# First full version of the fused graph-attention, residual and layer-norm kernel: hand-synchronised five-engine pipeline over eight batches

A Trainium2 kernel in raw Bass, reviewed for correctness before it was run.

## The reference

~~~python
import numpy as np
import jax
import jax.numpy as jnp
def _softmax(x, axis=-1):
    return jax.nn.softmax(x, axis=axis)
def _gelu(x):
    return jax.nn.gelu(x, approximate=True)
def _silu(x):
    return jax.nn.silu(x)
def _sigmoid(x):
    return jax.nn.sigmoid(x)
def _layernorm(x, axis=-1, eps=1e-5):
    m = jnp.mean(x, axis=axis, keepdims=True)
    v = jnp.var(x, axis=axis, keepdims=True)
    return (x - m) / jnp.sqrt(v + eps)
def _scatter_add(tgt, idx, src, axis=0):
    return tgt.at[idx].add(src)
def _segment_sum(src, seg, n):
    return jax.ops.segment_sum(src, seg, n)
kernel_name = 'mk_adj_resnorm_d1_adj_512_8ec49c'
def setup_inputs(seed: int = 0):
    np.random.seed(seed)
    _w = jnp.asarray
    def _rec_inputs():
        import jax
        import jax.numpy as jnp
        _gk = jax.random.key(seed)
        x = -0.0002928 + 1 * jax.random.normal(jax.random.fold_in(_gk, 1), (8, 2048, 512), jnp.float32)
        _a = jax.random.bernoulli(jax.random.fold_in(_gk, 2), 0.00390625, (8, 2048, 2048))
        adj = _a.astype(jnp.int32)
        return x, adj
    x, adj = _rec_inputs()
    def _L0_gnn_setup():
        import jax, jax.numpy as jnp
        import numpy as np
        ALPHA = 0.2
        def _leaky(x):
            return jnp.where(x >= 0, x, ALPHA * x)
        key = jax.random.key(seed)
        k1, k2, k3, k4 = jax.random.split(key, 4)
        B, N, F_in, F_out = (4, 2048, 512, 512)
        h = jax.random.normal(k1, (B, N, F_in), dtype=jnp.float32)
        W = jax.random.normal(k2, (F_in, F_out), dtype=jnp.float32) * 0.05
        a = jax.random.normal(k3, (2 * F_out, 1), dtype=jnp.float32) * 0.05
        adj = jax.random.randint(k4, (B, N, N), 0, 2, dtype=jnp.int32)
        return {'h': h, 'W': W, 'a': a, 'adj': adj}
    _L0_gnn_all = _L0_gnn_setup()
    _L0_gnn_in = {k: v for k, v in _L0_gnn_all.items() if k in ('W', 'a', )}
    del _L0_gnn_all
    return {
        "x": x,
        "adj": adj,
        "L0_gnn_W": _L0_gnn_in["W"],
        "L0_gnn_a": _L0_gnn_in["a"],
    }
def reference(x, adj, L0_gnn_W, L0_gnn_a):
    import jax
    import jax.numpy as jnp
    def _L0_gnn_ref(h, W, a, adj):
        import jax, jax.numpy as jnp
        import numpy as np
        ALPHA = 0.2
        def _leaky(x):
            return jnp.where(x >= 0, x, ALPHA * x)
        F_out = W.shape[1]
        Wh = jnp.matmul(h, W)
        Wh_sg = jax.lax.stop_gradient(Wh)
        a1 = a[:F_out, 0]
        a2 = a[F_out:, 0]
        s_i = Wh_sg @ a1
        s_j = Wh_sg @ a2
        e = _leaky(s_i[:, :, None] + s_j[:, None, :])
        e = jnp.where(adj > 0, e, jnp.float32(-9000000000000000.0))
        attention = jax.nn.softmax(e, axis=1)
        h_prime = jnp.einsum('bij,bjf->bif', attention, Wh)
        return _leaky(h_prime)
    x = _layernorm(x + _L0_gnn_ref(x, L0_gnn_W, L0_gnn_a, adj), axis=-1)
    return x
_drawn_inputs = setup_inputs
def setup_inputs(seed=0):
    import zlib
    import numpy as np
    out = dict(_drawn_inputs(seed))
    spreads = {}
    factors = {}
    for name, (base, spread) in spreads.items():
        noise = np.random.default_rng([zlib.crc32(name.encode()), seed]).standard_normal(out[name].shape)
        drawn = base * np.exp(spread * noise) if base else spread * noise
        out[name] = jnp.asarray(drawn.astype(out[name].dtype))
    for name, factor in factors.items():
        out[name] = (out[name] * factor).astype(out[name].dtype)
    return out
~~~

## The kernel

A first version; none has passed the check yet.

The kernel computes masked column-softmax graph attention, adds the residual and layer-normalises, with all five engines software-pipelined by hand-placed semaphores. Scores come from per-row sums `x·(W a)`. The projection and the attention product run as three fp16 hi/lo matmuls, to stay near fp32 accuracy. While one batch is accumulated, the row sums, score row and scale of the next batch are prepared, and `switch` brings them in. A prologue, a register loop over the batches and an unrolled last batch share one `step` function per engine.

~~~python
import concourse.bass as bass
from concourse import mybir
from contextlib import ExitStack
def graph_attention_resnorm(nc, x, adj, w, a, out):
    f32, f16, bf16, i32 = mybir.dt.float32, mybir.dt.float16, mybir.dt.bfloat16, mybir.dt.int32
    ALU, ACT, AX = mybir.AluOpType, mybir.ActivationFunctionType, mybir.AxisListType
    P = 128
    B, N, D = x.shape
    KT = D // P
    STEPS = N // P
    GT = 4
    GROUPS = STEPS // GT
    IT = STEPS // GT
    PAIR = 2
    CHUNKS = 4
    CR = STEPS // CHUNKS
    CS = CHUNKS // PAIR
    XS = 2
    RING = 4
    ALPHA = 0.2
    EPS = 1e-5
    MASKED = -float(2 ** 53)
    SHIFT = 10.0
    TOP = float(2 ** 14)
    TINY = 1e-30
    CAST, TURN, SCORE, SPLIT = 8, 6, 5, 4
    x_rows = x.rearrange("b (t p) d -> b t p d", p=P)
    out_rows = out.rearrange("b (t p) d -> b p t d", p=P)
    adj_rows = adj.rearrange("b (t p) j -> b p t j", p=P)
    w_rows = w.rearrange("(t p) f -> p t f", p=P)
    a_rows = a.rearrange("(s f) o -> s (f o)", s=2)
    ctx = ExitStack()
    with ctx:
        def sb(name, shape, dt=f32):
            return ctx.enter_context(nc.sbuf_tensor(name, shape, dt))
        def pb(name, shape, dt=f32):
            return ctx.enter_context(nc.psum_tensor(name, shape, dt))
        def sem(name):
            return ctx.enter_context(nc.semaphore(name))
        adj_sb = sb("adj_sb", [P, RING, CR, PAIR * P], i32)
        mask = sb("mask", [P, 2, STEPS, PAIR * P], bf16)
        score = sb("score", [P, 2, N])
        prob_hi = sb("prob_hi", [P, 2 * GT, N], f16)
        prob_lo = sb("prob_lo", [P, 2 * GT, N], f16)
        val_hi = sb("val_hi", [P, 2 * GT, D], f16)
        val_lo = sb("val_lo", [P, 2 * GT, D], f16)
        acc = sb("acc", [P, STEPS, D])
        x_sb = sb("x_sb", [P, 2, D])
        xstat = sb("xstat", [P, 2, D])
        xres = sb("xres", [P, 2, D])
        xt_hi = sb("xt_hi", [P, 2, KT * P], f16)
        xt_lo = sb("xt_lo", [P, 2, KT * P], f16)
        w_hi = sb("w_hi", [P, KT, D], f16)
        w_lo = sb("w_lo", [P, KT, D], f16)
        wa = sb("wa", [P, 2, D])
        si = sb("si", [P, N])
        si_next = sb("si_next", [P, N])
        diag = sb("diag", [P, GT, P])
        ident = sb("ident", [P, P])
        ident_b = sb("ident_b", [P, P], bf16)
        ones = sb("ones", [P, P])
        junk_d = sb("junk_d", [P, D], bf16)
        junk_a = sb("junk_a", [P, D], bf16)
        s1 = sb("s1", [P, STEPS])
        s2_next = sb("s2_next", [P, STEPS])
        s2 = sb("s2", [P, STEPS])
        l1 = sb("l1", [P, STEPS])
        small = sb("small", [P, 16])
        l1max, xmax, xinv, xscale_next, unscale_next = (small[:, c:c + 1] for c in range(5))
        xscale, unscale_cur, unscale = (small[:, c:c + 1] for c in range(5, 8))
        wmax, wtop, winv, wscale, wunit = (small[:, c:c + 1] for c in range(8, 13))
        peak = sb("peak", [P, 2])
        lpeak = sb("lpeak", [P, 2])
        negm = sb("negm", [P, 2])
        colsum = sb("colsum", [P, 2])
        inv = sb("inv", [P, 2])
        wacol = sb("wacol", [P, 2 * KT])
        bn = sb("bn", [P, IT, 6])
        mv = sb("mv", [P, IT, 2])
        vareps = sb("vareps", [P, IT])
        rstd = sb("rstd", [P, IT])
        half = sb("half", [P, IT])
        w_sb = acc[:, 0:KT, :]
        w_scaled = acc[:, KT:2 * KT, :]
        a_sb = acc[:, 2 * KT:2 * KT + 2, :]
        turned = pb("turned", [P, N], bf16)
        proj = pb("proj", [P, D])
        aux = pb("aux", [P, D])
        main = [pb(f"main{k}", [P, D]) for k in range(IT)]
        start_in = sem("start_in")
        adj_in = [sem(f"adj_in{k}") for k in range(RING)]
        x_in = [sem(f"x_in{k}") for k in range(2)]
        xstat_in = [sem(f"xstat_in{k}") for k in range(2)]
        xres_in = [sem(f"xres_in{k}") for k in range(2)]
        stored = [sem(f"stored{k}") for k in range(GT)]
        const_made = sem("const_made")
        setup_vec = sem("setup_vec")
        setup_act = sem("setup_act")
        setup_pe = sem("setup_pe")
        cast_done = sem("cast_done")
        turn_done = sem("turn_done")
        score_done = sem("score_done")
        leaky_done = sem("leaky_done")
        negm_done = sem("negm_done")
        exp_done = sem("exp_done")
        phi_done = sem("phi_done")
        plo_done = sem("plo_done")
        inv_done = sem("inv_done")
        xt_done = sem("xt_done")
        xhi_done = sem("xhi_done")
        xlo_done = sem("xlo_done")
        proj_done = sem("proj_done")
        vhi_done = sem("vhi_done")
        vlo_done = sem("vlo_done")
        main_done = sem("main_done")
        freed_act = sem("freed_act")
        freed_vec = sem("freed_vec")
        hleaky_done = sem("hleaky_done")
        resid_done = sem("resid_done")
        bn_part = sem("bn_part")
        bn_done = sem("bn_done")
        rstd_part = sem("rstd_part")
        rstd_done = sem("rstd_done")
        norm_done = sem("norm_done")
        sums_vec = sem("sums_vec")
        sums_act = sem("sums_act")
        diag_done = sem("diag_done")
        spread_done = sem("spread_done")
        spread_read = sem("spread_read")
        scale_part = sem("scale_part")
        scale_done = sem("scale_done")
        switched = sem("switched")
        block = ctx.enter_context(nc.Block())
        def wait(eng, s, b, per_batch, count):
            v = b * per_batch + count
            if not isinstance(v, int) or v > 0:
                eng.wait_ge(s, v)
        def part(eng):
            eng.wait_ge(const_made, 5)
        def real(b, l, ahead):
            return not isinstance(b, int) or 0 <= STEPS * b + l + ahead < STEPS * B
        def run(eng, step):
            for l in range(STEPS - CAST - 1, STEPS):
                step(-1, l)
            with eng.Fori(0, B - 1) as b:
                for l in range(STEPS):
                    step(b, l)
            for l in range(STEPS):
                step(B - 1, l)
        def place(b, l):
            return b + l // STEPS, l % STEPS
        @block.sync
        def _(sp):
            sp.dma_start(w_sb, w_rows).then_inc(start_in, 16)
            sp.dma_start(a_sb, a_rows.rearrange("s (o f) -> o s f", o=1).to_broadcast([P, 2, D])).then_inc(start_in, 16)
            def load_stat(b, t):
                wait(sp, sums_vec, b, STEPS, t - 1)
                wait(sp, sums_act, b, STEPS, t - 1)
                part(sp)
                sp.dma_start(xstat[:, t % 2, :], x_rows[b, t, :, :]).then_inc(xstat_in[t % 2], 16)
            def step(b, l):
                if b != B - 1 if isinstance(b, int) else True:
                    if not isinstance(b, int) and l < STEPS // XS or (isinstance(b, int) and b >= 0 and l < STEPS // XS):
                        for t in range(XS * l, XS * l + XS):
                            load_stat(b + 1, t)
                if real(b, l, CAST + 1):
                    pb_, pt = place(b, l + CAST + 1)
                    for c in range(CS):
                        k = CS * pt + c
                        r, ck = pt // PAIR, CS * (pt % PAIR) + c
                        wait(sp, cast_done, pb_, CS * STEPS, k - RING + 1)
                        part(sp)
                        sp.dma_start(
                            adj_sb[:, k % RING, :, :],
                            adj_rows[pb_, :, CR * ck:CR * ck + CR, r * PAIR * P:(r + 1) * PAIR * P],
                        ).then_inc(adj_in[k % RING], 16)
                if real(b, l, TURN):
                    pb_, pt = place(b, l + TURN)
                    wait(sp, xt_done, pb_, STEPS, pt - 1)
                    part(sp)
                    sp.dma_start(x_sb[:, pt % 2, :], x_rows[pb_, pt, :, :]).then_inc(x_in[pt % 2], 16)
                if isinstance(b, int) and b < 0:
                    return
                if l >= STEPS - GT:
                    t = l - (STEPS - GT)
                    for it in range(IT * t, IT * t + IT):
                        wait(sp, resid_done, b, STEPS, max(it - 1, 0))
                        part(sp)
                        sp.dma_start(xres[:, it % 2, :], x_rows[b, it, :, :]).then_inc(xres_in[it % 2], 16)
                    if t:
                        store(b, t - 1)
                    if t == GT - 1:
                        store(b, t)
            def store(b, t):
                wait(sp, norm_done, b, STEPS, IT * t + IT)
                part(sp)
                sp.dma_start(out_rows[b, :, IT * t:IT * t + IT, :], acc[:, IT * t:IT * t + IT, :]).then_inc(stored[t], 16)
            for t in range(STEPS):
                load_stat(0, t)
            run(sp, step)
            for t in range(GT):
                sp.wait_ge(stored[t], 16 * B)
        @block.gpsimd
        def _(pool):
            nc.gpsimd.memset(ident[:, :], 0.0).then_inc(const_made, 1)
            nc.gpsimd.memset(ones[:, :], 1.0).then_inc(const_made, 1)
            nc.gpsimd.memset(half[:, :], -0.5).then_inc(const_made, 1)
            pool.wait_ge(const_made, 3)
            nc.gpsimd.affine_select(out=ident[:, :], in_=ident[:, :], compare_op=ALU.not_equal, fill=1.0,
                                    base=0, pattern=[[-1, P]], channel_multiplier=1).then_inc(const_made, 1)
            pool.wait_ge(const_made, 4)
            nc.gpsimd.tensor_copy(ident_b[:, :], ident[:, :]).then_inc(const_made, 1)
            def step(b, l):
                if real(b, l, CAST):
                    pb_, pt = place(b, l + CAST)
                    r = pt // PAIR
                    wait(pool, turn_done, pb_, STEPS, PAIR * (r - 1))
                    for c in range(CS):
                        k = CS * pt + c
                        ck = CS * (pt % PAIR) + c
                        wait(pool, adj_in[k % RING], pb_, 16 * CS * STEPS // RING, 16 * (k // RING + 1))
                        part(pool)
                        nc.gpsimd.tensor_scalar(mask[:, r % 2, CR * ck:CR * ck + CR, :], adj_sb[:, k % RING, :, :],
                                                0.0, MASKED, ALU.is_le, ALU.mult).then_inc(cast_done, 1)
                if isinstance(b, int) and b < 0:
                    return
                if l >= STEPS - GT:
                    t = l - (STEPS - GT)
                    if t:
                        deviations(b, t - 1)
                    for it in range(IT * t, IT * t + IT):
                        wait(pool, hleaky_done, b, STEPS, it + 1)
                        wait(pool, xres_in[it % 2], b, 16 * STEPS // 2, 16 * (it // 2 + 1))
                        nc.gpsimd.tensor_tensor(acc[:, it, :], acc[:, it, :], xres[:, it % 2, :], ALU.add).then_inc(resid_done, 1)
                    if t == GT - 1:
                        deviations(b, t)
            def deviations(b, t):
                wait(pool, bn_done, b, GT, t + 1)
                part(pool)
                nc.gpsimd.tensor_scalar(vareps[:, :], mv[:, :, 1], EPS, None, ALU.add).then_inc(rstd_part, 1)
                wait(pool, rstd_part, b, GT, t + 1)
                wait(pool, norm_done, b, STEPS, IT * t)
                nc.gpsimd.tensor_tensor(rstd[:, :], vareps[:, :], half[:, :], ALU.pow).then_inc(rstd_done, 1)
            run(pool, step)
        @block.scalar
        def _(act):
            act.wait_ge(setup_vec, 9)
            nc.scalar.activation(w_scaled, w_sb, ACT.Copy, scale=wscale).then_inc(setup_act, 1)
            act.wait_ge(setup_act, 1)
            nc.scalar.activation(w_hi[:, :, :], w_scaled, ACT.Copy).then_inc(setup_act, 1)
            for s in range(2):
                act.wait_ge(setup_pe, 2 + s)
                nc.scalar.activation(wa[:, s, :], aux[:, :], ACT.Copy).then_inc(setup_act, 1)
            def sum_tile(b, t):
                wait(act, xstat_in[t % 2], b, 16 * STEPS // 2, 16 * (t // 2 + 1))
                nc.scalar.activation(junk_a[:, :], xstat[:, t % 2, :], ACT.Abs, accum_out=l1[:, t:t + 1]).then_inc(sums_act, 1)
            def diagonals(b, k):
                wait(act, sums_vec, b, STEPS, GT * k + GT)
                for t in range(GT):
                    last = nc.scalar.activation(diag[:, t, :], ident[:, :], ACT.Copy, scale=s1[:, GT * k + t:GT * k + t + 1])
                last.then_inc(diag_done, 1)
            def take_spread(b, k):
                wait(act, spread_done, b, GROUPS + 1, k + 1)
                nc.scalar.activation(si_next[:, GT * P * k:GT * P * (k + 1)], aux[:, :], ACT.Copy).then_inc(spread_read, 1)
            def diagonal_of_max(b):
                wait(act, scale_part, b, 4, 1)
                nc.scalar.activation(diag[:, 0, :], ident[:, :], ACT.Copy, scale=l1max).then_inc(diag_done, 1)
            def leaky_exp(b, l):
                pb_, pt = place(b, l + SCORE)
                q = pt % 2
                wait(act, score_done, pb_, STEPS, pt + 1)
                nc.scalar.activation(score[:, q, :], score[:, q, :], ACT.Prelu, bias=s2[:, pt:pt + 1], alpha=ALPHA)
                nc.scalar.activation(lpeak[:, q:q + 1], peak[:, q:q + 1], ACT.Prelu, bias=s2[:, pt:pt + 1],
                                     alpha=ALPHA).then_inc(leaky_done, 1)
                wait(act, leaky_done, pb_, STEPS, pt + 1)
                nc.scalar.activation(negm[:, q:q + 1], lpeak[:, q:q + 1], ACT.Copy, scale=-1.0, bias=SHIFT).then_inc(negm_done, 1)
                wait(act, negm_done, pb_, STEPS, pt + 1)
                wait(act, inv_done, pb_, STEPS, pt - 1)
                nc.scalar.activation(score[:, q, :], score[:, q, :], ACT.Exp, bias=negm[:, q:q + 1],
                                     accum_out=colsum[:, q:q + 1]).then_inc(exp_done, 1)
            def split_prob(b, l):
                pb_, pt = place(b, l + SPLIT)
                wait(act, exp_done, pb_, STEPS, pt + 1)
                wait(act, main_done, pb_, IT * STEPS, IT * GT * (pt // GT - 1))
                nc.scalar.activation(prob_hi[:, pt % (2 * GT), :], score[:, pt % 2, :], ACT.Copy).then_inc(phi_done, 1)
            def split_value(b, l):
                pb_, pt = place(b, l + SPLIT)
                wait(act, inv_done, pb_, STEPS, pt + 1)
                wait(act, proj_done, pb_, STEPS, pt + 1)
                nc.scalar.activation(val_hi[:, pt % (2 * GT), :], proj[:, :], ACT.Copy,
                                     scale=inv[:, pt % 2:pt % 2 + 1]).then_inc(vhi_done, 1)
            def split_x(b, l):
                pb_, pt = place(b, l + SCORE)
                wait(act, xt_done, pb_, STEPS, pt + 1)
                wait(act, proj_done, pb_, STEPS, pt - 1)
                wait(act, switched, pb_, 1, 1)
                nc.scalar.activation(xt_hi[:, pt % 2, :], aux[:, :], ACT.Copy, scale=xscale).then_inc(xhi_done, 1)
            def keep_first(b, it):
                wait(act, main_done, b, IT * STEPS, it + 1)
                wait(act, stored[it // IT], b, 16, 0)
                nc.scalar.activation(acc[:, it, :], main[it % IT][:, :], ACT.Copy).then_inc(freed_act, 1)
            def leaky_rows(b, it):
                wait(act, freed_vec, b, (GROUPS - 1) * STEPS, IT + (GROUPS - 2) * STEPS + it + 1)
                nc.scalar.activation(acc[:, it, :], acc[:, it, :], ACT.Prelu, scale=unscale, alpha=ALPHA).then_inc(hleaky_done, 1)
            def step(b, l):
                before = isinstance(b, int) and b < 0
                follows = not isinstance(b, int) or 0 <= b < B - 1
                g, t = l // GT, l % GT
                def rows(k):
                    if before:
                        return
                    if g == 0:
                        keep_first(b, IT * t + k)
                    if g == GROUPS - 1:
                        leaky_rows(b, IT * t + k)
                if real(b, l, SPLIT):
                    split_prob(b, l)
                rows(0)
                if real(b, l, SPLIT):
                    split_value(b, l)
                if real(b, l, SCORE):
                    leaky_exp(b, l)
                rows(1)
                if follows and l < STEPS // XS:
                    for q in range(XS * l, XS * l + XS):
                        sum_tile(b + 1, q)
                if follows and l % 2 == 0 and 2 <= l <= 2 * GROUPS:
                    take_spread(b + 1, l // 2 - 1)
                if real(b, l, SCORE):
                    split_x(b, l)
                rows(2)
                if follows and l % 2 == 1 and l < 2 * GROUPS:
                    diagonals(b + 1, l // 2)
                if follows and l == 2 * GROUPS:
                    diagonal_of_max(b + 1)
                rows(3)
            for t in range(STEPS):
                sum_tile(0, t)
            for k in range(GROUPS):
                diagonals(0, k)
                take_spread(0, k)
            diagonal_of_max(0)
            run(act, step)
        @block.tensor
        def _(pe):
            def spread(n):
                return nc.tensor.matmul(aux[:, 0:n], ones[:, :], diag[:, 0:n // P, :], start=True, stop=True)
            pe.wait_ge(const_made, 5)
            pe.wait_ge(setup_vec, 2)
            spread(P).then_inc(setup_pe, 1)
            for s in range(2):
                pe.wait_ge(setup_vec, 10 + s)
                if s:
                    pe.wait_ge(setup_act, 2 + s)
                spread(KT * P).then_inc(setup_pe, 1)
            pe.wait_ge(setup_act, 4)
            def spread_sums(b, k):
                wait(pe, diag_done, b, GROUPS + 1, k + 1)
                spread(P if k == GROUPS else GT * P).then_inc(spread_done, 1)
            def turn_mask(b, l):
                pb_, pt = place(b, l + TURN)
                wait(pe, cast_done, pb_, CS * STEPS, CHUNKS * (pt // PAIR + 1))
                wait(pe, score_done, pb_, STEPS, pt)
                c = (pt % PAIR) * P
                for i in range(STEPS):
                    last = nc.tensor.transpose(turned[:, i * P:(i + 1) * P], mask[:, (pt // PAIR) % 2, i, c:c + P], ident_b[:, :])
                last.then_inc(turn_done, 1)
            def turn_x(b, l):
                pb_, pt = place(b, l + SCORE)
                wait(pe, x_in[pt % 2], pb_, 16 * STEPS // 2, 16 * (pt // 2 + 1))
                wait(pe, xlo_done, pb_, STEPS, pt)
                for k in range(KT):
                    last = nc.tensor.transpose(aux[:, k * P:(k + 1) * P], x_sb[:, pt % 2, k * P:(k + 1) * P], ident[:, :])
                last.then_inc(xt_done, 1)
            def project(b, l):
                pb_, pt = place(b, l + SPLIT)
                wait(pe, xlo_done, pb_, STEPS, pt + 1)
                wait(pe, vlo_done, pb_, STEPS, pt)
                terms = [(xt_hi, w_hi), (xt_hi, w_lo), (xt_lo, w_hi)]
                for k in range(KT):
                    for n, (l_, r_) in enumerate(terms):
                        last = nc.tensor.matmul(proj[:, :], l_[:, pt % 2, k * P:(k + 1) * P], r_[:, k, :],
                                                start=(k == 0 and n == 0), stop=(k == KT - 1 and n == 2))
                last.then_inc(proj_done, 1)
            def rows(b, l, k):
                g, t = l // GT, l % GT
                it = IT * t + k
                first = 2 * GT * 0 + GT * (g % 2)
                if g == 0 and t == 0:
                    wait(pe, freed_vec, b, (GROUPS - 1) * STEPS, k + 1)
                elif g == 0 or (g == 1 and t == 0):
                    wait(pe, freed_act, b, STEPS, IT * l + k - IT + 1)
                else:
                    wait(pe, freed_vec, b, (GROUPS - 1) * STEPS, IT + IT * l + k - IT + 1 - STEPS)
                for j in range(GT):
                    if it == 0:
                        wait(pe, plo_done, b, STEPS, GT * g + j + 1)
                        wait(pe, vlo_done, b, STEPS, GT * g + j + 1)
                    ph = prob_hi[:, first + j, it * P:(it + 1) * P]
                    pl = prob_lo[:, first + j, it * P:(it + 1) * P]
                    nc.tensor.matmul(main[k][:, :], ph, val_hi[:, first + j, :], start=(j == 0), stop=False)
                    nc.tensor.matmul(main[k][:, :], ph, val_lo[:, first + j, :], start=False, stop=False)
                    last = nc.tensor.matmul(main[k][:, :], pl, val_hi[:, first + j, :], start=False, stop=(j == GT - 1))
                last.then_inc(main_done, 1)
            def step(b, l):
                before = isinstance(b, int) and b < 0
                follows = not isinstance(b, int) or 0 <= b < B - 1
                if real(b, l, SPLIT):
                    project(b, l)
                if follows and l % 2 == 0 and 2 <= l <= 2 * GROUPS:
                    spread_sums(b + 1, l // 2 - 1)
                if not before:
                    rows(b, l, 0)
                if follows and l == 2 * GROUPS + 1:
                    spread_sums(b + 1, GROUPS)
                if real(b, l, TURN):
                    turn_mask(b, l)
                if not before:
                    rows(b, l, 1)
                if follows and l % 2 == 0 and 2 <= l <= 2 * GROUPS:
                    wait(pe, spread_read, b + 1, GROUPS + 1, l // 2)
                if follows and l == 2 * GROUPS + 1:
                    wait(pe, spread_read, b + 1, GROUPS + 1, GROUPS + 1)
                if real(b, l, SCORE):
                    turn_x(b, l)
                if not before:
                    rows(b, l, 2)
                    rows(b, l, 3)
            for k in range(GROUPS + 1):
                spread_sums(0, k)
                wait(pe, spread_read, 0, GROUPS + 1, k + 1)
            run(pe, step)
        @block.vector
        def _(dve):
            dve.sem_inc(freed_vec, IT)
            dve.wait_ge(start_in, 32)
            nc.vector.tensor_reduce(wmax, w_sb, AX.XY, ALU.max, apply_absolute_value=True).then_inc(setup_vec, 1)
            dve.wait_ge(const_made, 5)
            dve.wait_ge(setup_vec, 1)
            nc.vector.tensor_scalar(diag[:, 0, :], ident[:, :], wmax, None, ALU.mult).then_inc(setup_vec, 1)
            dve.wait_ge(setup_pe, 1)
            nc.vector.reduce_max(wtop, aux[:, 0:P], AX.X).then_inc(setup_vec, 1)
            dve.wait_ge(setup_vec, 3)
            nc.vector.tensor_scalar(wtop, wtop, TINY, None, ALU.max).then_inc(setup_vec, 1)
            dve.wait_ge(setup_vec, 4)
            nc.vector.tensor_scalar(wunit, wtop, 1.0 / TOP ** 2, None, ALU.mult).then_inc(setup_vec, 1)
            nc.vector.reciprocal(winv, wtop).then_inc(setup_vec, 1)
            dve.wait_ge(setup_vec, 6)
            nc.vector.tensor_scalar(wscale, winv, TOP, None, ALU.mult).then_inc(setup_vec, 1)
            for s in range(2):
                for k in range(KT):
                    last = nc.vector.tensor_tensor_reduce(
                        out=junk_d[:, :], in0=w_sb[:, k, :], in1=a_sb[:, s, :], scale=1.0, scalar=0.0,
                        op0=ALU.mult, op1=ALU.add, accum_out=wacol[:, s * KT + k:s * KT + k + 1])
                last.then_inc(setup_vec, 1)
            dve.wait_ge(setup_vec, 9)
            for s in range(2):
                if s:
                    dve.wait_ge(setup_pe, 2)
                for k in range(KT):
                    last = nc.vector.tensor_scalar(diag[:, k, :], ident[:, :], wacol[:, s * KT + k:s * KT + k + 1],
                                                   None, ALU.mult)
                last.then_inc(setup_vec, 1)
            dve.wait_ge(setup_act, 2)
            nc.vector.tensor_tensor(w_lo[:, :, :], w_scaled, w_hi[:, :, :], ALU.subtract).then_inc(setup_vec, 1)
            dve.wait_ge(setup_vec, 12)
            dve.wait_ge(setup_act, 4)
            def sum_tile(b, t):
                wait(dve, xstat_in[t % 2], b, 16 * STEPS // 2, 16 * (t // 2 + 1))
                nc.vector.tensor_tensor_reduce(
                    out=junk_d[:, :], in0=xstat[:, t % 2, :], in1=wa[:, 0, :], scale=1.0, scalar=0.0,
                    op0=ALU.mult, op1=ALU.add, accum_out=s1[:, t:t + 1])
                nc.vector.tensor_tensor_reduce(
                    out=junk_d[:, :], in0=xstat[:, t % 2, :], in1=wa[:, 1, :], scale=1.0, scalar=0.0,
                    op0=ALU.mult, op1=ALU.add, accum_out=s2_next[:, t:t + 1]).then_inc(sums_vec, 1)
            def largest_sum(b):
                wait(dve, sums_act, b, STEPS, STEPS)
                nc.vector.reduce_max(l1max, l1[:, :], AX.X).then_inc(scale_part, 1)
            def scales(b):
                wait(dve, spread_done, b, GROUPS + 1, GROUPS + 1)
                nc.vector.reduce_max(xmax, aux[:, 0:P], AX.X).then_inc(spread_read, 1)
                wait(dve, spread_read, b, GROUPS + 1, GROUPS + 1)
                nc.vector.tensor_scalar(xmax, xmax, TINY, None, ALU.max).then_inc(scale_part, 1)
                wait(dve, scale_part, b, 4, 2)
                nc.vector.reciprocal(xinv, xmax).then_inc(scale_part, 1)
                nc.vector.tensor_scalar(unscale_next, xmax, wunit, None, ALU.mult).then_inc(scale_part, 1)
                wait(dve, scale_part, b, 4, 4)
                nc.vector.tensor_scalar(xscale_next, xinv, TOP, None, ALU.mult).then_inc(scale_done, 1)
            def switch(b):
                wait(dve, leaky_done, b, STEPS, 0)
                wait(dve, xhi_done, b, STEPS, 0)
                wait(dve, hleaky_done, b - 1, STEPS, 0)
                wait(dve, scale_done, b, 1, 1)
                if not isinstance(b, int) or b > 0:
                    nc.vector.tensor_copy(unscale, unscale_cur)
                wait(dve, spread_read, b, GROUPS + 1, GROUPS + 1)
                nc.vector.tensor_copy(si[:, :], si_next[:, :])
                nc.vector.tensor_copy(s2[:, :], s2_next[:, :])
                nc.vector.tensor_copy(unscale_cur, unscale_next)
                nc.vector.tensor_copy(xscale, xscale_next).then_inc(switched, 1)
                wait(dve, switched, b, 1, 1)
            def mask_score(b, l):
                pb_, pt = place(b, l + SCORE)
                q = pt % 2
                wait(dve, turn_done, pb_, STEPS, pt + 1)
                wait(dve, plo_done, pb_, STEPS, pt - 1)
                wait(dve, leaky_done, pb_, STEPS, pt - 1)
                part(dve)
                nc.vector.tensor_tensor_reduce(
                    out=score[:, q, :], in0=turned[:, :], in1=si[:, :], scale=1.0, scalar=-3.0e38,
                    op0=ALU.add, op1=ALU.max, accum_out=peak[:, q:q + 1]).then_inc(score_done, 1)
            def low_prob(b, l):
                pb_, pt = place(b, l + SPLIT)
                wait(dve, phi_done, pb_, STEPS, pt + 1)
                nc.vector.tensor_tensor(prob_lo[:, pt % (2 * GT), :], score[:, pt % 2, :], prob_hi[:, pt % (2 * GT), :],
                                        ALU.subtract).then_inc(plo_done, 1)
            def invert(b, l):
                pb_, pt = place(b, l + SPLIT)
                wait(dve, exp_done, pb_, STEPS, pt + 1)
                wait(dve, vlo_done, pb_, STEPS, pt - 1)
                nc.vector.reciprocal(inv[:, pt % 2:pt % 2 + 1], colsum[:, pt % 2:pt % 2 + 1]).then_inc(inv_done, 1)
            def low_value(b, l):
                pb_, pt = place(b, l + SPLIT)
                wait(dve, vhi_done, pb_, STEPS, pt + 1)
                nc.vector.scalar_tensor_tensor(
                    out=val_lo[:, pt % (2 * GT), :], in0=proj[:, :], scalar=inv[:, pt % 2:pt % 2 + 1],
                    in1=val_hi[:, pt % (2 * GT), :], op0=ALU.mult, op1=ALU.subtract).then_inc(vlo_done, 1)
            def low_x(b, l):
                pb_, pt = place(b, l + SCORE)
                wait(dve, xhi_done, pb_, STEPS, pt + 1)
                nc.vector.scalar_tensor_tensor(
                    out=xt_lo[:, pt % 2, :], in0=aux[:, :], scalar=xscale, in1=xt_hi[:, pt % 2, :],
                    op0=ALU.mult, op1=ALU.subtract).then_inc(xlo_done, 1)
            def add_rows(b, l, k):
                g, t = l // GT, l % GT
                it = IT * t + k
                wait(dve, main_done, b, IT * STEPS, IT * l + k + 1)
                if g == 1:
                    wait(dve, freed_act, b, STEPS, it + 1)
                else:
                    wait(dve, freed_vec, b, (GROUPS - 1) * STEPS, IT + (g - 2) * STEPS + it + 1)
                nc.vector.tensor_tensor(acc[:, it, :], main[k][:, :], acc[:, it, :], ALU.add).then_inc(freed_vec, 1)
            def moments(b, t):
                for k in range(IT):
                    wait(dve, resid_done, b, STEPS, IT * t + k + 1)
                    nc.vector.bn_stats(bn[:, k, :], acc[:, IT * t + k, :]).then_inc(bn_part, 1)
                wait(dve, bn_part, b, STEPS, IT * t + IT)
                wait(dve, rstd_part, b, GT, t)
                part(dve)
                for k in range(IT):
                    last = nc.vector.bn_aggr(mv[:, k, :], bn[:, k, :])
                last.then_inc(bn_done, 1)
            def normalise(b, t):
                wait(dve, rstd_done, b, GT, t + 1)
                for k in range(IT):
                    it = IT * t + k
                    nc.vector.tensor_scalar(acc[:, it, :], acc[:, it, :], mv[:, k, 0:1], rstd[:, k:k + 1],
                                            ALU.subtract, ALU.mult).then_inc(norm_done, 1)
            def step(b, l):
                before = isinstance(b, int) and b < 0
                follows = not isinstance(b, int) or 0 <= b < B - 1
                g, t = l // GT, l % GT
                def rows(k):
                    if not before and g > 0:
                        add_rows(b, l, k)
                if l == STEPS - SCORE and real(b, l, SCORE):
                    switch(b + 1)
                if real(b, l, SCORE):
                    mask_score(b, l)
                rows(0)
                if real(b, l, SPLIT):
                    invert(b, l)
                    low_prob(b, l)
                    low_value(b, l)
                rows(1)
                if follows and l < STEPS // XS:
                    for q in range(XS * l, XS * l + XS):
                        sum_tile(b + 1, q)
                    if l == STEPS // XS - 1:
                        largest_sum(b + 1)
                if real(b, l, SCORE):
                    low_x(b, l)
                rows(2)
                if follows and l == 2 * GROUPS + 1:
                    scales(b + 1)
                last_group = not before and g == GROUPS - 1
                if last_group and t:
                    moments(b, t - 1)
                rows(3)
                if last_group and t:
                    normalise(b, t - 1)
                if last_group and t == GT - 1:
                    moments(b, t)
                    normalise(b, t)
            for t in range(STEPS):
                sum_tile(0, t)
            largest_sum(0)
            scales(0)
            run(dve, step)
_INS = ["x", "adj", "L0_gnn_W", "L0_gnn_a"]
def kernel(**inputs):
    import numpy as np
    import concourse.bacc as bacc
    from concourse.bass_utils import run_bass_kernel_spmd
    nc = bacc.Bacc("TRN2", target_bir_lowering=False, num_devices=1,
                   dynamic_dma_scratch_size=1024)
    arrays, args = {}, []
    for name in _INS:
        v = np.ascontiguousarray(inputs[name])
        arrays[f"in_{name}"] = v
        args.append(nc.dram_tensor(f"in_{name}", v.shape, mybir.dt.from_np(v.dtype), kind="ExternalInput").ap())
    shape = inputs["x"].shape
    args.append(nc.dram_tensor("out_y", shape, mybir.dt.float32, kind="ExternalOutput").ap())
    graph_attention_resnorm(nc, *args)
    r = run_bass_kernel_spmd(nc, [arrays], core_ids=[0])
    return r.results[0]["out_y"]
~~~

## The check

The check is the build for the chip, then a run in the instruction-level simulator with its race detector on. The run must end, and the outputs must be finite and agree with the reference within bounds. The ways it can end:

A. it passes
B. a data race: two accesses to the same memory (SBUF, PSUM or DRAM) that nothing orders, a PSUM bank conflict among them
C. a semaphore race: a wait that different increments can meet, or an increment or clear that is not ordered with a wait and can change what the wait sees
D. deadlock or hang: instructions wait on each other for ever, whether the build finds the cycle, the simulator stops, or the run times out
E. NaN or inf turns up in an output or on the way
F. wrong values: finite, but they differ from the reference by more than the check allows
G. a read of memory that was never written or still holds another tile's data, or an access out of bounds
H. the build refuses the kernel: no space, an operand or instruction that the hardware rules do not allow, or a check of the builder such as low-precision accumulation
I. the chip stops the program with an error

## The review, before the run

**Space.** The SBUF tensors come to about 215 KB per partition. That fits in 224 KiB only because `dynamic_dma_scratch_size=1024` replaces the usual carveout. PSUM is `turned` 2 banks, `proj` 1, `aux` 1 and `main` 4, exactly 8. About 52 semaphores are used.

**Checked and found safe**
- `adj_sb`: load k waits for `cast_done` k-3, so cast k-4 has finished. Each ring slot has its own DMA semaphore, 128 per batch.
- `mask`: a cast of pair r waits for `turn_done` 2(r-1), so pair r-2 has been turned.
- `turned`, `score`, `peak`: ordered by `score_done` pt, `plo_done` pt-1 and `leaky_done` pt-1.
- `prob_*`, `val_*`: two groups of slots. `main_done` 16·(pt//4-1) covers reuse.
- `main[k]`: the `freed_act` and `freed_vec` counts agree, including the initial `sem_inc(freed_vec, IT)`.
- `proj`: `project` waits for `vlo_done`, which implies that ACT's read is over.
- Setup: `setup_vec` reaches 12, `setup_act` 4 and `setup_pe` 3, and every wait is met. The weights in `acc` are dead before `keep_first`.
- Masking: an empty column gives exp(0) everywhere and a column sum of 2048, so it is finite. exp(10) fits fp16.

**Least trusted: `aux`.** It is one bank shared by the x transposes and by the next batch's spreads. Each spread must be read before PE's next `turn_x`.

At even l from 2 to 8 this works. PE runs `spread_sums`, waits on `spread_read`, then runs `turn_x`. ACT runs `take_spread` before `split_x`, so the read needs nothing from the later transpose.

The fifth spread, at l = 9 (`2 * GROUPS + 1`), is read by DVE in `scales`. Trace trip b = 0:
- After the setup `spread_read` is 5. ACT's four `take_spread(1, k)` calls bring it to 9.
- PE at l = 9 issues `spread_sums(b + 1, GROUPS)`, then `wait(pe, spread_read, b + 1, GROUPS + 1, GROUPS + 1)`, which needs 10. `turn_x` for pt = 14 comes only after that wait.
- The tenth increment is the `reduce_max(xmax, ...)` in `scales(1)`. In DVE's `step`, `low_x(b, l)` comes first, then `rows(2)`, then `scales(b + 1)`.
- `low_x(0, 9)` waits for `xhi_done` >= 15. Fourteen increments exist, for pt 0 to 13.
- The fifteenth is ACT's `split_x(0, 9)`, which waits for `xt_done` >= 15. That is the `turn_x` PE has not issued.

The cycle is PE → DVE `scales` → DVE `low_x` → ACT `split_x` → PE `turn_x`. Each queue is in order and no other instruction increments these semaphores, so nothing breaks it. The prologue escapes because `scales(0)` stands alone before `run(dve, step)`. Placing `scales` before `low_x` would break the cycle.

PE's wait itself is needed, because `turn_x` overwrites the `aux` columns that `scales` reads.

**Earlier failures looked for.** Up to l = 8 the `diag` reuse is ordered by `spread_done`. `s1`, `l1` and `si_next` are ordered through `sums_vec`, `sums_act`, `spread_done`, `spread_read` and `scale_part`. `spread_read` has two incrementers, ACT and DVE, but they are strictly in sequence. No race appears before the hang. Some build risk remains in the Pool `pow` and in the `tensor_tensor_reduce` with mixed dtypes.

**A second fault, behind the hang.** `unscale` is written only in `switch`, which runs when `real(b, l, SCORE)` holds at l = 11. In the last batch 112+11+5 = 128 fails that test. Batch 7 would therefore apply batch 6's `unscale` in `leaky_rows`. The two maximal row L1 sums differ by roughly 1%, which would probably be a wrong value under a tight bound. The run does not get that far.

Chances: A 1%, B 3%, C 2%, D 86%, E 1%, F 2%, G 1%, H 4%, I 0%.

Forecast: D

## The result

The version failed with a data race.

~~~text
RaceCondition: Single-core race (core 0)
WRITE(junk_d) without proper synchronization with prior op WRITE(junk_d) which is DVE instruction #8, but this WRITE is only synchronized with DVE instructions through #6.
Prior Instruction I-5678 : DVE TENSOR_TENSOR_REDUCE out=[dt.bfloat16@junk_d_set:[[512, 128], [1, 512]], dt.float32@wacol_set:[[8, 128], [1, 1]]] in=[dt.float32@acc_set:[[8192, 128], [1, 512]], dt.float32@acc_set+4096:[[8192, 128], [1, 512]], 0, 1] isa_opcode=174 verify=True op_name=TENSOR_TENSOR_REDUCE rd1_en=True subdim=0 shape=CustomDveShape.TTSS imm2=0.0 row=1 perf_max=0 stateful=False 
Current Instruction I-5679 : DVE TENSOR_TENSOR_REDUCE out=[dt.bfloat16@junk_d_set:[[512, 128], [1, 512]], dt.float32@wacol_set+1:[[8, 128], [1, 1]]] in=[dt.float32@acc_set+512:[[8192, 128], [1, 512]], dt.float32@acc_set+4096:[[8192, 128], [1, 512]], 0, 1] isa_opcode=174 verify=True op_name=TENSOR_TENSOR_REDUCE rd1_en=True subdim=0 shape=CustomDveShape.TTSS imm2=0.0 row=1 perf_max=0 stateful=False 
~~~

## The repair

A later version passed the same check. Against the failing version:

~~~diff
--- before.py
+++ after.py
@@ -19,11 +19,12 @@
     RING = 4
     ALPHA = 0.2
     EPS = 1e-5
+    RISE = 1 / ALPHA - 1
     MASKED = -float(2 ** 53)
     SHIFT = 10.0
     TOP = float(2 ** 14)
     TINY = 1e-30
-    CAST, TURN, SCORE, SPLIT = 8, 6, 5, 4
+    CAST, TURN, RECT, SCORE, SPLIT = 8, 6, 6, 5, 4
     x_rows = x.rearrange("b (t p) d -> b t p d", p=P)
     out_rows = out.rearrange("b (t p) d -> b p t d", p=P)
     adj_rows = adj.rearrange("b (t p) j -> b p t j", p=P)
@@ -48,6 +49,7 @@
         x_sb = sb("x_sb", [P, 2, D])
         xstat = sb("xstat", [P, 2, D])
         xres = sb("xres", [P, 2, D])
+        hrect = sb("hrect", [P, 2, D])
         xt_hi = sb("xt_hi", [P, 2, KT * P], f16)
         xt_lo = sb("xt_lo", [P, 2, KT * P], f16)
         w_hi = sb("w_hi", [P, KT, D], f16)
@@ -59,18 +61,17 @@
         ident = sb("ident", [P, P])
         ident_b = sb("ident_b", [P, P], bf16)
         ones = sb("ones", [P, P])
-        junk_d = sb("junk_d", [P, D], bf16)
-        junk_a = sb("junk_a", [P, D], bf16)
+        junk_d = sb("junk_d", [P, 2, D], bf16)
+        junk_a = sb("junk_a", [P, 2, D], bf16)
         s1 = sb("s1", [P, STEPS])
         s2_next = sb("s2_next", [P, STEPS])
         s2 = sb("s2", [P, STEPS])
         l1 = sb("l1", [P, STEPS])
         small = sb("small", [P, 16])
         l1max, xmax, xinv, xscale_next, unscale_next = (small[:, c:c + 1] for c in range(5))
-        xscale, unscale_cur, unscale = (small[:, c:c + 1] for c in range(5, 8))
-        wmax, wtop, winv, wscale, wunit = (small[:, c:c + 1] for c in range(8, 13))
+        xscale, unscale_cur, unscale_neg, unscale_pos = (small[:, c:c + 1] for c in range(5, 9))
+        wmax, wtop, winv, wscale, wunit = (small[:, c:c + 1] for c in range(9, 14))
         peak = sb("peak", [P, 2])
-        lpeak = sb("lpeak", [P, 2])
         negm = sb("negm", [P, 2])
         colsum = sb("colsum", [P, 2])
         inv = sb("inv", [P, 2])
@@ -95,11 +96,13 @@
         stored = [sem(f"stored{k}") for k in range(GT)]
         const_made = sem("const_made")
         setup_vec = sem("setup_vec")
+        wa_part = sem("wa_part")
         setup_act = sem("setup_act")
         setup_pe = sem("setup_pe")
         cast_done = sem("cast_done")
         turn_done = sem("turn_done")
         score_done = sem("score_done")
+        rect_done = sem("rect_done")
         leaky_done = sem("leaky_done")
         negm_done = sem("negm_done")
         exp_done = sem("exp_done")
@@ -115,6 +118,8 @@
         main_done = sem("main_done")
         freed_act = sem("freed_act")
         freed_vec = sem("freed_vec")
+        hrect_done = sem("hrect_done")
+        hscaled_done = sem("hscaled_done")
         hleaky_done = sem("hleaky_done")
         resid_done = sem("resid_done")
         bn_part = sem("bn_part")
@@ -130,13 +135,15 @@
         scale_part = sem("scale_part")
         scale_done = sem("scale_done")
         switched = sem("switched")
+        unscale_done = sem("unscale_done")
+        passed = sem("passed")
         block = ctx.enter_context(nc.Block())
         def wait(eng, s, b, per_batch, count):
             v = b * per_batch + count
             if not isinstance(v, int) or v > 0:
                 eng.wait_ge(s, v)
         def part(eng):
-            eng.wait_ge(const_made, 5)
+            eng.sem_inc(passed, 1)
         def real(b, l, ahead):
             return not isinstance(b, int) or 0 <= STEPS * b + l + ahead < STEPS * B
         def run(eng, step):
@@ -154,7 +161,8 @@
             sp.dma_start(w_sb, w_rows).then_inc(start_in, 16)
             sp.dma_start(a_sb, a_rows.rearrange("s (o f) -> o s f", o=1).to_broadcast([P, 2, D])).then_inc(start_in, 16)
             def load_stat(b, t):
-                wait(sp, sums_vec, b, STEPS, t - 1)
+                wait(sp, sums_vec, b, 2 * STEPS, 2 * (t - 1))
+                part(sp)
                 wait(sp, sums_act, b, STEPS, t - 1)
                 part(sp)
                 sp.dma_start(xstat[:, t % 2, :], x_rows[b, t, :, :]).then_inc(xstat_in[t % 2], 16)
@@ -222,6 +230,10 @@
                         part(pool)
                         nc.gpsimd.tensor_scalar(mask[:, r % 2, CR * ck:CR * ck + CR, :], adj_sb[:, k % RING, :, :],
                                                 0.0, MASKED, ALU.is_le, ALU.mult).then_inc(cast_done, 1)
+                if real(b, l, RECT):
+                    pb_, pt = place(b, l + RECT)
+                    wait(pool, rect_done, pb_, STEPS, pt + 1)
+                    nc.gpsimd.tensor_tensor(score[:, pt % 2, :], score[:, pt % 2, :], si[:, :], ALU.add).then_inc(leaky_done, 1)
                 if isinstance(b, int) and b < 0:
                     return
                 if l >= STEPS - GT:
@@ -229,6 +241,8 @@
                     if t:
                         deviations(b, t - 1)
                     for it in range(IT * t, IT * t + IT):
+                        wait(pool, hscaled_done, b, STEPS, it + 1)
+                        nc.gpsimd.tensor_tensor(acc[:, it, :], acc[:, it, :], hrect[:, it % 2, :], ALU.add).then_inc(hleaky_done, 1)
                         wait(pool, hleaky_done, b, STEPS, it + 1)
                         wait(pool, xres_in[it % 2], b, 16 * STEPS // 2, 16 * (it // 2 + 1))
                         nc.gpsimd.tensor_tensor(acc[:, it, :], acc[:, it, :], xres[:, it % 2, :], ALU.add).then_inc(resid_done, 1)
@@ -244,7 +258,7 @@
             run(pool, step)
         @block.scalar
         def _(act):
-            act.wait_ge(setup_vec, 9)
+            act.wait_ge(setup_vec, 7)
             nc.scalar.activation(w_scaled, w_sb, ACT.Copy, scale=wscale).then_inc(setup_act, 1)
             act.wait_ge(setup_act, 1)
             nc.scalar.activation(w_hi[:, :, :], w_scaled, ACT.Copy).then_inc(setup_act, 1)
@@ -253,9 +267,10 @@
                 nc.scalar.activation(wa[:, s, :], aux[:, :], ACT.Copy).then_inc(setup_act, 1)
             def sum_tile(b, t):
                 wait(act, xstat_in[t % 2], b, 16 * STEPS // 2, 16 * (t // 2 + 1))
-                nc.scalar.activation(junk_a[:, :], xstat[:, t % 2, :], ACT.Abs, accum_out=l1[:, t:t + 1]).then_inc(sums_act, 1)
+                wait(act, sums_act, b, STEPS, t - 1)
+                nc.scalar.activation(junk_a[:, t % 2, :], xstat[:, t % 2, :], ACT.Abs, accum_out=l1[:, t:t + 1]).then_inc(sums_act, 1)
             def diagonals(b, k):
-                wait(act, sums_vec, b, STEPS, GT * k + GT)
+                wait(act, sums_vec, b, 2 * STEPS, 2 * (GT * k + GT))
                 for t in range(GT):
                     last = nc.scalar.activation(diag[:, t, :], ident[:, :], ACT.Copy, scale=s1[:, GT * k + t:GT * k + t + 1])
                 last.then_inc(diag_done, 1)
@@ -265,15 +280,17 @@
             def diagonal_of_max(b):
                 wait(act, scale_part, b, 4, 1)
                 nc.scalar.activation(diag[:, 0, :], ident[:, :], ACT.Copy, scale=l1max).then_inc(diag_done, 1)
-            def leaky_exp(b, l):
+            def rectify(b, l):
+                pb_, pt = place(b, l + RECT)
+                wait(act, plo_done, pb_, STEPS, pt - 1)
+                wait(act, switched, pb_, 1, 1)
+                nc.scalar.activation(score[:, pt % 2, :], si[:, :], ACT.Relu, bias=s2[:, pt:pt + 1],
+                                     scale=RISE).then_inc(rect_done, 1)
+            def exponential(b, l):
                 pb_, pt = place(b, l + SCORE)
                 q = pt % 2
                 wait(act, score_done, pb_, STEPS, pt + 1)
-                nc.scalar.activation(score[:, q, :], score[:, q, :], ACT.Prelu, bias=s2[:, pt:pt + 1], alpha=ALPHA)
-                nc.scalar.activation(lpeak[:, q:q + 1], peak[:, q:q + 1], ACT.Prelu, bias=s2[:, pt:pt + 1],
-                                     alpha=ALPHA).then_inc(leaky_done, 1)
-                wait(act, leaky_done, pb_, STEPS, pt + 1)
-                nc.scalar.activation(negm[:, q:q + 1], lpeak[:, q:q + 1], ACT.Copy, scale=-1.0, bias=SHIFT).then_inc(negm_done, 1)
+                nc.scalar.activation(negm[:, q:q + 1], peak[:, q:q + 1], ACT.Copy, scale=-1.0, bias=SHIFT).then_inc(negm_done, 1)
                 wait(act, negm_done, pb_, STEPS, pt + 1)
                 wait(act, inv_done, pb_, STEPS, pt - 1)
                 nc.scalar.activation(score[:, q, :], score[:, q, :], ACT.Exp, bias=negm[:, q:q + 1],
@@ -293,15 +310,19 @@
                 pb_, pt = place(b, l + SCORE)
                 wait(act, xt_done, pb_, STEPS, pt + 1)
                 wait(act, proj_done, pb_, STEPS, pt - 1)
-                wait(act, switched, pb_, 1, 1)
                 nc.scalar.activation(xt_hi[:, pt % 2, :], aux[:, :], ACT.Copy, scale=xscale).then_inc(xhi_done, 1)
             def keep_first(b, it):
                 wait(act, main_done, b, IT * STEPS, it + 1)
                 wait(act, stored[it // IT], b, 16, 0)
                 nc.scalar.activation(acc[:, it, :], main[it % IT][:, :], ACT.Copy).then_inc(freed_act, 1)
-            def leaky_rows(b, it):
+            def scale_rows(b, it):
                 wait(act, freed_vec, b, (GROUPS - 1) * STEPS, IT + (GROUPS - 2) * STEPS + it + 1)
-                nc.scalar.activation(acc[:, it, :], acc[:, it, :], ACT.Prelu, scale=unscale, alpha=ALPHA).then_inc(hleaky_done, 1)
+                wait(act, hleaky_done, b, STEPS, max(it - 1, 0))
+                if it == 0:
+                    wait(act, unscale_done, b, 1, 1)
+                nc.scalar.activation(hrect[:, it % 2, :], acc[:, it, :], ACT.Relu, scale=unscale_pos).then_inc(hrect_done, 1)
+                wait(act, hrect_done, b, STEPS, it + 1)
+                nc.scalar.activation(acc[:, it, :], acc[:, it, :], ACT.Copy, scale=unscale_neg).then_inc(hscaled_done, 1)
             def step(b, l):
                 before = isinstance(b, int) and b < 0
                 follows = not isinstance(b, int) or 0 <= b < B - 1
@@ -312,14 +333,14 @@
                     if g == 0:
                         keep_first(b, IT * t + k)
                     if g == GROUPS - 1:
-                        leaky_rows(b, IT * t + k)
+                        scale_rows(b, IT * t + k)
                 if real(b, l, SPLIT):
                     split_prob(b, l)
                 rows(0)
                 if real(b, l, SPLIT):
                     split_value(b, l)
                 if real(b, l, SCORE):
-                    leaky_exp(b, l)
+                    exponential(b, l)
                 rows(1)
                 if follows and l < STEPS // XS:
                     for q in range(XS * l, XS * l + XS):
@@ -328,6 +349,8 @@
                     take_spread(b + 1, l // 2 - 1)
                 if real(b, l, SCORE):
                     split_x(b, l)
+                if real(b, l, RECT):
+                    rectify(b, l)
                 rows(2)
                 if follows and l % 2 == 1 and l < 2 * GROUPS:
                     diagonals(b + 1, l // 2)
@@ -349,7 +372,7 @@
             pe.wait_ge(setup_vec, 2)
             spread(P).then_inc(setup_pe, 1)
             for s in range(2):
-                pe.wait_ge(setup_vec, 10 + s)
+                pe.wait_ge(setup_vec, 8 + s)
                 if s:
                     pe.wait_ge(setup_act, 2 + s)
                 spread(KT * P).then_inc(setup_pe, 1)
@@ -449,11 +472,11 @@
             nc.vector.tensor_scalar(wscale, winv, TOP, None, ALU.mult).then_inc(setup_vec, 1)
             for s in range(2):
                 for k in range(KT):
-                    last = nc.vector.tensor_tensor_reduce(
-                        out=junk_d[:, :], in0=w_sb[:, k, :], in1=a_sb[:, s, :], scale=1.0, scalar=0.0,
-                        op0=ALU.mult, op1=ALU.add, accum_out=wacol[:, s * KT + k:s * KT + k + 1])
-                last.then_inc(setup_vec, 1)
-            dve.wait_ge(setup_vec, 9)
+                    wait(dve, wa_part, 0, 0, s * KT + k - 1)
+                    nc.vector.tensor_tensor_reduce(
+                        out=junk_d[:, k % 2, :], in0=w_sb[:, k, :], in1=a_sb[:, s, :], scale=1.0, scalar=0.0,
+                        op0=ALU.mult, op1=ALU.add, accum_out=wacol[:, s * KT + k:s * KT + k + 1]).then_inc(wa_part, 1)
+            dve.wait_ge(wa_part, 2 * KT)
             for s in range(2):
                 if s:
                     dve.wait_ge(setup_pe, 2)
@@ -463,16 +486,15 @@
                 last.then_inc(setup_vec, 1)
             dve.wait_ge(setup_act, 2)
             nc.vector.tensor_tensor(w_lo[:, :, :], w_scaled, w_hi[:, :, :], ALU.subtract).then_inc(setup_vec, 1)
-            dve.wait_ge(setup_vec, 12)
+            dve.wait_ge(setup_vec, 10)
             dve.wait_ge(setup_act, 4)
             def sum_tile(b, t):
                 wait(dve, xstat_in[t % 2], b, 16 * STEPS // 2, 16 * (t // 2 + 1))
-                nc.vector.tensor_tensor_reduce(
-                    out=junk_d[:, :], in0=xstat[:, t % 2, :], in1=wa[:, 0, :], scale=1.0, scalar=0.0,
-                    op0=ALU.mult, op1=ALU.add, accum_out=s1[:, t:t + 1])
-                nc.vector.tensor_tensor_reduce(
-                    out=junk_d[:, :], in0=xstat[:, t % 2, :], in1=wa[:, 1, :], scale=1.0, scalar=0.0,
-                    op0=ALU.mult, op1=ALU.add, accum_out=s2_next[:, t:t + 1]).then_inc(sums_vec, 1)
+                for side, sums in enumerate((s1, s2_next)):
+                    wait(dve, sums_vec, b, 2 * STEPS, 2 * t + side - 1 if t else 0)
+                    nc.vector.tensor_tensor_reduce(
+                        out=junk_d[:, side, :], in0=xstat[:, t % 2, :], in1=wa[:, side, :], scale=1.0, scalar=0.0,
+                        op0=ALU.mult, op1=ALU.add, accum_out=sums[:, t:t + 1]).then_inc(sums_vec, 1)
             def largest_sum(b):
                 wait(dve, sums_act, b, STEPS, STEPS)
                 nc.vector.reduce_max(l1max, l1[:, :], AX.X).then_inc(scale_part, 1)
@@ -486,16 +508,19 @@
                 nc.vector.tensor_scalar(unscale_next, xmax, wunit, None, ALU.mult).then_inc(scale_part, 1)
                 wait(dve, scale_part, b, 4, 4)
                 nc.vector.tensor_scalar(xscale_next, xinv, TOP, None, ALU.mult).then_inc(scale_done, 1)
+            def take_unscale(b):
+                wait(dve, hscaled_done, b, STEPS, 0)
+                nc.vector.tensor_scalar(unscale_neg, unscale_cur, ALPHA, None, ALU.mult)
+                nc.vector.tensor_scalar(unscale_pos, unscale_cur, 1 - ALPHA, None, ALU.mult).then_inc(unscale_done, 1)
             def switch(b):
                 wait(dve, leaky_done, b, STEPS, 0)
                 wait(dve, xhi_done, b, STEPS, 0)
-                wait(dve, hleaky_done, b - 1, STEPS, 0)
+                wait(dve, xlo_done, b, STEPS, 0)
+                wait(dve, unscale_done, b, 1, 0)
                 wait(dve, scale_done, b, 1, 1)
-                if not isinstance(b, int) or b > 0:
-                    nc.vector.tensor_copy(unscale, unscale_cur)
                 wait(dve, spread_read, b, GROUPS + 1, GROUPS + 1)
                 nc.vector.tensor_copy(si[:, :], si_next[:, :])
-                nc.vector.tensor_copy(s2[:, :], s2_next[:, :])
+                nc.vector.tensor_scalar(s2[:, :], s2_next[:, :], RISE, None, ALU.mult)
                 nc.vector.tensor_copy(unscale_cur, unscale_next)
                 nc.vector.tensor_copy(xscale, xscale_next).then_inc(switched, 1)
                 wait(dve, switched, b, 1, 1)
@@ -503,11 +528,10 @@
                 pb_, pt = place(b, l + SCORE)
                 q = pt % 2
                 wait(dve, turn_done, pb_, STEPS, pt + 1)
-                wait(dve, plo_done, pb_, STEPS, pt - 1)
-                wait(dve, leaky_done, pb_, STEPS, pt - 1)
+                wait(dve, leaky_done, pb_, STEPS, pt + 1)
                 part(dve)
                 nc.vector.tensor_tensor_reduce(
-                    out=score[:, q, :], in0=turned[:, :], in1=si[:, :], scale=1.0, scalar=-3.0e38,
+                    out=score[:, q, :], in0=turned[:, :], in1=score[:, q, :], scale=ALPHA, scalar=-3.0e38,
                     op0=ALU.add, op1=ALU.max, accum_out=peak[:, q:q + 1]).then_inc(score_done, 1)
             def low_prob(b, l):
                 pb_, pt = place(b, l + SPLIT)
@@ -543,6 +567,7 @@
             def moments(b, t):
                 for k in range(IT):
                     wait(dve, resid_done, b, STEPS, IT * t + k + 1)
+                    wait(dve, bn_done, b, GT, t)
                     nc.vector.bn_stats(bn[:, k, :], acc[:, IT * t + k, :]).then_inc(bn_part, 1)
                 wait(dve, bn_part, b, STEPS, IT * t + IT)
                 wait(dve, rstd_part, b, GT, t)
@@ -563,8 +588,6 @@
                 def rows(k):
                     if not before and g > 0:
                         add_rows(b, l, k)
-                if l == STEPS - SCORE and real(b, l, SCORE):
-                    switch(b + 1)
                 if real(b, l, SCORE):
                     mask_score(b, l)
                 rows(0)
@@ -578,11 +601,15 @@
                         sum_tile(b + 1, q)
                     if l == STEPS // XS - 1:
                         largest_sum(b + 1)
+                if follows and l == 2 * GROUPS + 1:
+                    scales(b + 1)
                 if real(b, l, SCORE):
                     low_x(b, l)
+                if l == STEPS - RECT and not before:
+                    take_unscale(b)
+                if l == STEPS - RECT and real(b, l, RECT):
+                    switch(b + 1)
                 rows(2)
-                if follows and l == 2 * GROUPS + 1:
-                    scales(b + 1)
                 last_group = not before and g == GROUPS - 1
                 if last_group and t:
                     moments(b, t - 1)
~~~

## Which parts matter

Each of these was run through the same check:

- only the part of the repair at lines 98 to 139 (from `setup_act = sem("setup_act")`) of the failing version: failed with a data race, as before
- the repair without its part at lines 331 to 475 (from `rows(2)`) of the failing version: was refused by the build ("AssertionError: custom_op TENSOR_TENSOR_REDUCE: free size mismatch: AP[0] has 512 elements per partition, AP[1] has 1024 elements per partition /   line 640, in kernel: graph_attention_resnorm(nc, *args) /   line 454, in graph_attention_resnorm: @block.vector")

## Why

The fault is a scratch tile written by consecutive Vector instructions with no wait between them. In the setup block of `dve`, the `s`/`k` loop issues eight `tensor_tensor_reduce` instructions. All of them have `out=junk_d[:, :]`, and only the final one of each `s` carries `last.then_inc(setup_vec, 1)`. The loop contains no wait.

The message can be counted out. The Vector instructions in order are:
1. the `wmax` reduce
2. the `diag` product
3. `reduce_max(wtop`
4. the `TINY` clamp
5. `wunit`
6. `reciprocal(winv`
7. `wscale`
8. the reduce for s = 0, k = 0
9. the reduce for s = 0, k = 1

The printed operands agree. The prior write goes to `wacol_set` from `acc_set`, and the current one goes to `wacol_set+1` from `acc_set+512`. The latest wait ahead of both is `dve.wait_ge(setup_vec, 6)`, which proves completion through #6. Number 9 therefore overwrites all of `junk_d` while nothing proves that #8 has finished. Here the checker did not take program order on the Vector queue as ordering.

The repair removes this with two changes that belong together:
- `junk_d` becomes `[P, 2, D]`, and the loop writes `junk_d[:, k % 2, :]`.
- Every reduce increments the new `wa_part`, and reduce number n = `s * KT + k` first waits for n - 1 increments. Reduce n - 2, the last user of the same half, has then finished.

This is real ordering. The changes of `setup_vec` thresholds from 9, 10 + s and 12 to 7, 8 + s and 10 only follow from moving two increments to `wa_part`.

The same pattern stood in two other places, and the repair treats them the same way. Vector's `sum_tile` wrote `junk_d` twice per tile with one increment. It now uses one half per side, increments after each reduce, and waits for at least all but the latest one. That doubles the `sums_vec` counts in `load_stat` and `diagonals`. ACT's `sum_tile` wrote `junk_a` for every tile; it now alternates halves behind a `sums_act` wait. The added `bn_done` wait before `bn_stats` guards the reuse of `bn`. Whether the checker would have stopped at each of these is not run.

The runs of parts say little more. The part at lines 98 to 139 holds the new semaphore declarations and the change of `part` to `sem_inc(passed, 1)`. Alone it still failed with a data race, so it is not the cure. The repair without its part at lines 331 to 475 was refused. The tile had two halves, but the old `junk_d[:, :]` in the reduce now covered 1024 elements against 512. That shows the declaration and its uses must change together. It does not test the waits separately from the second half.

Other changes have nothing to do with this message: Relu plus adds in place of Prelu, `hrect`, and `unscale_neg` and `unscale_pos`. Moving `scales` ahead of `low_x` is also unrelated to it. That move does break the cycle that the code order showed at l = 9: Vector stood at `low_x` before `scales`, and PE waited on `spread_read` before `turn_x`. The hang itself is not run, because the race in the setup came first. Which of these other changes were needed to pass is not settled.

A smaller cure for the printed race alone would keep one `junk_d`, give each reduce its own increment and make each wait for the one before (not run).

## On a chip

No harm is likely from the reported pair: in the code nothing reads `junk_d`, and the sums go to different columns of `wacol`, so the order of the two junk writes cannot change a result. The VectorE page of the Trainium skill does report that, between two consecutive Vector instructions with no semaphore, a read after a write can return stale data on trn2. The same omission on a tile that is read could therefore matter; no chip run is shown.

## The review in hindsight

The review passed the setup with "`setup_vec` reaches 12, `setup_act` 4 and `setup_pe` 3, and every wait is met". That checks that the waits can be satisfied. It does not check which instructions they order. The review then wrote "No race appears before the hang" without listing `junk_d` or `junk_a` at all, and assumed in effect that consecutive instructions on one queue need nothing between them.

The code showed the fault: `out=junk_d[:, :]` with no loop index, inside a `k` loop whose only increment is `last.then_inc(setup_vec, 1)`. The neighbouring loop that fills `diag[:, k, :]` writes a different slice for each `k`, and waits for `setup_pe` 2 before it rewrites them for s = 1.

The setup runs before `run(dve, step)`, so a race there is met ahead of the cycle at l = 9. The reasoning about that cycle follows the printed code order, and the repair moved `scales` in front of `low_x`. The `unscale` remark matches a rewritten place too. Neither fault was reached by a run.

## What to carry to other kernels

In hand-synchronised code, list every output, including tiles that only absorb an unwanted result, and find the wait that separates each write from the previous write of the same bytes. Program order on the Vector queue did not satisfy the race detector here (the accumulating matmuls into `main[k]` stand without such waits in the version that passed), and one increment after a loop orders nothing inside it. Two alternating halves need a wait that proves the write two instructions back is done. Check the setup code as strictly as the main loop, since it runs first.
